# A change to a kernel

A Trainium2 kernel in raw Bass. Each change is traced through the code before it is run; then its result is given, and at the end why.

## The inputs

The reference program's inputs, by name, type and shape:

~~~text
x: float32 [4, 512, 512]
ctx_2048: float32 [4, 512, 512]
L0_ffn_Wr: float32 [512, 8]
L0_ffn_Wg: float32 [8, 512, 512]
L0_ffn_Wu: float32 [8, 512, 512]
L0_ffn_Wd: float32 [8, 512, 512]
~~~

## The kernel

This version passes the check below. Parts that the changes do not touch are left out, as marked.

~~~python
from contextlib import ExitStack
import concourse.bass as bass
from concourse import mybir
F32 = mybir.dt.float32
F32R = mybir.dt.float32r
BF16 = mybir.dt.bfloat16
I32 = mybir.dt.int32
U32 = mybir.dt.uint32
ALU = mybir.AluOpType
ACT = mybir.ActivationFunctionType
AX_X = mybir.AxisListType.X
ds = bass.ds
P = 128
B, S, D = 4, 512, 512
E, F, TOPK = 8, 512, 2
KC = D // P
TB = S // P
NT = B * TB
LN_EPS = 1e-5
FP8_MAX, ACT_EPS, W_EPS = 448.0, 1e-4, 1e-6
CAP = B * S + P
ZROW = E * CAP
NTILE = (TOPK * B * S + E * (P - 1)) // P
NFULL = TOPK * B * S // P
FLIGHT = 8
T_PAR, T_WREADY, T_ROW, T_PAD, T_FREE, T_LAST, T_LOW, T_TILES, T_END = 0, 40, 80, 120, 128, 136, 138, 139, 140
EXP_MASK = 0x7F800000
MIN_NORMAL = 2.0 ** -6
ROUND_AT = 1.5 * 2.0 ** 20
class Chain:
    def __init__(self, eng, sem, per, i):
        self.eng, self.sem, self.per, self.start, self.n = eng, sem, per, i * per, 0
    def add(self, ins):
        ins.then_inc(self.sem, 1)
        self.n += 1
    def sync(self):
        self.eng.wait_ge(self.sem, self.start + self.n)
    def sync_alone(self, wait_alone):
        wait_alone(self.eng, self.sem, self.start + self.n)
    def link(self, ins):
        self.add(ins)
        self.sync()
    def close(self):
        assert self.n == self.per, (self.n, self.per)
def xattn_moe(nc, x, ctx_in, Wr, Wg, Wu, Wd, out):
    with ExitStack() as ctx:
        def sb(name, shape, dt):
            return ctx.enter_context(nc.sbuf_tensor(name, shape, dt))
        def sem(name):
            return ctx.enter_context(nc.semaphore(name))
        x1 = sb("x1", [P, NT, D], F32)
        wsplit = sb("wsplit", [P, 2, 3, 2, KC, F], F32R)
        wraw = sb("wraw", [P, 2, KC, F], F32)
        cxq = sb("cxq", [P, 2 * TB, D], F32)
        ctxq = cxq[:, 0:TB, :]
        xq = cxq[:, TB:2 * TB, :]
        magx = sb("magx", [P, 2, D], F32)
        magc = sb("magc", [P, 2, D], F32)
        y2_even = sb("y2_even", [P, TB, D], F32)
        y2T = sb("y2T", [P, 2, KC, P], F32)
# ... lines 61 to 63 left out
        before = sb("before", [P, P], BF16)
# ... lines 65 to 71 left out
        eps = sb("eps", [P, 1], F32)
        stats = sb("stats", [P, 2, TB, 6], F32)
        mv = sb("mv", [P, 2, TB, 2], F32)
        sd = sb("sd", [P, 2, TB], F32)
        rstd = sb("rstd", [P, 2, TB], F32)
        nmr = sb("nmr", [P, 2, TB], F32)
        NB = TB * KC
        xmax = sb("xmax", [P, NB], F32)
        xsc = sb("xsc", [P, NB], F32)
# ... lines 81 to 106 left out
        cT = wsplit[:, 1, 0, :, :, :]
        y2 = (y2_even, wraw[:, 1, :, :])
        rows, hid = magx[:, 0, :], magx[:, 1, :]
        sg, yt = magc[:, 0, :], magc[:, 1, :]
        rT, hT = xT[:, 0, :, :, :], xT[:, 1, :, :, :]
        zero = xq[:, 0, :]
        blank = wsplit[:, 0, 2, 1, 0, :].bitcast(F32)
        fetch_buf = (wraw[:, :, :, :].rearrange("p s k f -> p (s k) f"), cxq)
        spare = ctxq[:, :, :].rearrange("p t d -> p (t d)")
        le = spare[:, 0:NTILE * E].rearrange("p (t e) -> p t e", e=E)
        le2 = spare[:, 512:512 + NTILE * E].rearrange("p (t e) -> p t e", e=E)
        over = spare[:, 1024:1024 + E * NT].rearrange("p (e j) -> p e j", j=NT)
        expo = spare[:, 1152:1152 + NT * E].rearrange("p (t e) -> p t e", e=E)
        expo2 = spare[:, 1280:1280 + NT * E].rearrange("p (t e) -> p t e", e=E)
        ohm = spare[:, 1408:1408 + 2 * NT * E].rearrange("p (a e) -> p a e", e=E)
        ps = [ctx.enter_context(nc.psum_tensor(f"ps{i}", [P, 512], F32)) for i in range(8)]
        ps_T, ps_at, ps_yT, ps_small = ps[0:4], ps[4:6], (ps[6], ps[3]), ps[7]
        ps_g, ps_u, ps_y, ps_hT, ps_rT = ps[0], ps[1], ps[4], ps[5], ps[2]
        grouped = nc.dram_tensor("grouped", [ZROW + P, D], F32, kind="Internal").ap()
        results = nc.dram_tensor("results", [NTILE * P, D], F32, kind="Internal").ap()
        x_rows = x.rearrange("b s d -> (b s) d")
        out_rows = out.rearrange("b s d -> (b s) d")
        weights = (Wg, Wu, Wd)
        x_loaded, ctx_loaded, wr_loaded = sem("x_loaded"), sem("ctx_loaded"), sem("wr_loaded")
        masks_ready, consts_ready, pool_set = sem("masks_ready"), sem("consts_ready"), sem("pool_set")
        dve_const = sem("dve_const")
        ctx_maxed, ctx_max_all, ctx_scaled = sem("ctx_maxed"), sem("ctx_max_all"), sem("ctx_scaled")
        x_scaled, ctx_quant, x_quant = sem("x_scaled"), sem("ctx_quant"), sem("x_quant")
        ln1_var, ln1_sd, ln1_ready, ln1_done = sem("ln1_var"), sem("ln1_sd"), sem("ln1_ready"), sem("ln1_done")
        ctx_biased, ctx_rounded, ctx_ready = sem("ctx_biased"), sem("ctx_rounded"), sem("ctx_ready")
        x_biased, x_rounded, xq_ready = sem("x_biased"), sem("x_rounded"), sem("xq_ready")
        cT_formed, cT_high, cT_low = sem("cT_formed"), sem("cT_high"), sem("cT_low")
        xT_formed, xT_high, xT_low = sem("xT_formed"), sem("xT_high"), sem("xT_low")
        attn_done, x1_ready = sem("attn_done"), sem("x1_ready")
        ln2_var, ln2_sd, ln2_ready, y2_ready = sem("ln2_var"), sem("ln2_sd"), sem("ln2_ready"), sem("y2_ready")
        yT_formed, yT_ready, logits_done = sem("yT_formed"), sem("yT_ready"), sem("logits_done")
        chosen, ranks_done, slots_ready = sem("chosen"), sem("ranks_done"), sem("slots_ready")
        scattered = sem("scattered")
        w_loaded = [sem("w_loaded0"), sem("w_loaded1")]
# ... lines 146 to 161 left out
        def wait_alone(eng, sem_, value):
            eng.wait_ge(sem_, value)
            eng.sem_inc(waited, 1)
        def table_value(eng, column, low, high=NTILE):
            return eng.value_load(tab[0:1, column:column + 1], min_val=low, max_val=high)
        block = ctx.enter_context(nc.Block())
        @block.sync
        def _(sp):
            def load_x(b):
                sp.dma_start(x1[:, TB * b:TB * b + TB, :],
                             x_rows[S * b:S * b + S, :].rearrange("(t p) d -> p t d", p=P)).then_inc(x_loaded, 16)
            def load_ctx(b):
                sp.dma_start(ctxq[:, :, :], ctx_in[b].rearrange("(t p) d -> p t d", p=P)).then_inc(ctx_loaded, 16)
            load_ctx(0)
            load_x(0)
            sp.dma_start(wr[:, :, :], Wr.rearrange("(k p) e -> p k e", p=P)).then_inc(wr_loaded, 16)
            for b in range(1, B):
                sp.wait_ge(x_loaded, 16 * b)
                load_x(b)
            for b in range(1, B):
                sp.wait_ge(cT_formed, TB * b)
                load_ctx(b)
                sp.wait_ge(blank_ready, 1)
                part = NTILE // (B - 1)
                sp.dma_start(results[(b - 1) * part * P:b * part * P, :].rearrange("(t p) d -> p t d", p=P),
                             blank.unsqueeze(1).broadcast_to([P, part, D])).then_inc(results_cleared, 16)
            sp.wait_ge(zero_ready, 1)
            sp.dma_start(grouped[ZROW:ZROW + P, :], zero).then_inc(padded, 16)
            sp.wait_ge(pads_ready, 1)
            for e in range(E):
                pad = sp.value_load(tab[0:1, T_PAD + e:T_PAD + e + 1], min_val=0, max_val=ZROW - P)
                sp.dma_start(grouped[ds(pad, P), :], zero).then_inc(padded, 16)
            sp.wait_ge(padded, 16 * (E + 1))
            sp.wait_ge(table_ready, 1)
            sp.wait_ge(scattered, 16 * 2 * NT)
            def load_rows(t):
                row = sp.value_load(tab[0:1, ds(T_ROW + t, 1)], min_val=0, max_val=ZROW)
                sp.dma_start(rows, grouped[ds(row, P), :]).then_inc(rows_loaded, 16)
            def store_result(t):
                sp.wait_ge(yt_ready, t + 1)
                sp.dma_start(results[ds(t * P, P), :], yt).then_inc(yt_stored, 16)
            load_rows(0)
            sp.wait_ge(rT_formed, 1)
            load_rows(1)
            sp.wait_ge(rT_formed, 2)
            load_rows(2)
            sp.wait_ge(results_cleared, 16 * (B - 1))
            def rows_and_result(t):
                sp.wait_ge(rT_formed, t + 2)
                load_rows(t + 2)
                store_result(t - 1)
            tiles_ = table_value(sp, T_TILES, NFULL)
            with sp.Fori(1, NFULL - 1) as t:
                rows_and_result(t)
            with sp.Fori(NFULL - 1, NTILE - 1) as t:
                with sp.If(t + 1 < tiles_):
                    rows_and_result(t)
            store_result(table_value(sp, T_LAST, NFULL - 2, NTILE - 2))
            store_result(table_value(sp, T_LAST + 1, NFULL - 1, NTILE - 1))
            with sp.Fori(0, NT) as i:
                sp.wait_ge(row_ready, i + 1)
                sp.dma_start(out_rows[ds(i * P, P), :],
                             x1[:, ds(i, 1), :].rearrange("p a d -> p (a d)")).then_inc(out_stored, 16)
            sp.wait_ge(out_stored, 16 * NT)
        @block.gpsimd
        def _(pool):
# ... lines 228 to 237 left out
            def load_weights(e, m, stage):
                src = weights[m][ds(e, 1)].rearrange("a (k p) f -> p (a k) f", p=P)
                pool.dma_start(wraw[:, stage, :, :], src).then_inc(w_loaded[stage], 16)
# ... lines 241 to 251 left out
            def ctx_max(b):
                pool.wait_ge(ctx_maxed, b + 1)
                nc.gpsimd.partition_all_reduce(cmax[:, :], cmaxp[:, :], P,
                                               bass.bass_isa.ReduceOp.max).then_inc(ctx_max_all, 1)
            def quantise_x(b, j):
                pool.wait_ge(x_scaled, b + 1)
                for k in range(KC):
                    v = xq[:, j, k * P:(k + 1) * P]
                    last = nc.gpsimd.tensor_scalar(v, v, xinv[:, KC * j + k:KC * j + k + 1], 1.0, ALU.mult, ALU.mult)
                last.then_inc(x_quant, 1)
            def round_off(b, j, buf, mag, biased, rounded):
                pool.wait_ge(biased, TB * b + j + 1)
                nc.gpsimd.tensor_tensor(buf[:, j, :], buf[:, j, :], mag[:, j % 2, :], ALU.subtract).then_inc(rounded, 1)
            def quantisation(b):
                ctx_max(b)
                for j in range(TB):
                    round_off(b, j, ctxq, magc, ctx_biased, ctx_rounded)
                    quantise_x(b, j)
                for j in range(TB):
                    round_off(b, j, xq, magx, x_biased, x_rounded)
            def scatter(b):
                pool.wait_ge(slots_ready, b + 1)
                for j in range(TB):
                    for c in range(2):
                        nc.gpsimd.indirect_dma_start(
                            grouped[:, :], bass.IndirectOffsetOnAxis(ap=slot_i[:, j, c:c + 1], axis=0),
                            y2[b % 2][:, j, :], None).then_inc(scattered, 16)
            load_weights(0, 0, 0)
            split_weights(0, 0, 0, 0, 0, None)
# ... lines 281 to 321 left out
            expert(E - 1, 1, 12, 9, 35, 0, False)
            def fetch(i, which, fetched):
                nc.gpsimd.indirect_dma_start(
                    fetch_buf[i // FLIGHT][:, i % FLIGHT, :], None, results[:, :],
                    bass.IndirectOffsetOnAxis(ap=yrow_i[:, i, which:which + 1], axis=0)).then_inc(fetched, 16)
            pool.wait_ge(mix_ready, 1)
            wait_alone(pool, yt_stored, table_value(pool, T_LOW, NFULL // 2) * 16)
# ... lines 329 to 335 left out
                fetch(i, 1, fetched_high[i % FLIGHT])
        @block.scalar
        def _(act):
            def ln1_deviation(b):
                act.wait_ge(ln1_var, b + 1)
                nc.scalar.activation(sd[:, 0, :], mv[:, 0, :, 1], ACT.Sqrt, bias=eps[:, :]).then_inc(ln1_sd, 1)
            def normalise(b, which, ready, out_, done):
                act.wait_ge(ready, b + 1)
                for j in range(TB):
                    nc.scalar.activation(out_[:, j, :], x1[:, TB * b + j, :], ACT.Identity, bias=nmr[:, which, j:j + 1],
                                         scale=rstd[:, which, j:j + 1]).then_inc(done, 1)
            def ln1(b):
                if b > 0:
                    act.wait_ge(xT_formed, TB * b)
                normalise(b, 0, ln1_ready, xq, ln1_done)
            def ln2(b):
                if b >= 2:
                    act.wait_ge(scattered, 32 * TB * (b - 1))
                normalise(b, 1, ln2_ready, y2[b % 2], y2_ready)
            def ln2_deviation(b):
                act.wait_ge(ln2_var, b + 1)
                nc.scalar.activation(sd[:, 1, :], mv[:, 1, :, 1], ACT.Sqrt, bias=eps[:, :]).then_inc(ln2_sd, 1)
            def scale_blocks(b, j, buf, factors, before_, count_before_, after_):
                act.wait_ge(before_, count_before_)
                for k in range(KC):
                    v = buf[:, j, k * P:(k + 1) * P]
                    last = nc.scalar.activation(v, v, ACT.Copy, scale=factors[:, KC * j + k:KC * j + k + 1])
                last.then_inc(after_, 1)
            def quantise_ctx(b, j):
                scale_blocks(b, j, ctxq, cinv, ctx_scaled, b + 1, ctx_quant)
            def dequantise(b):
                for j in range(TB):
                    scale_blocks(b, j, ctxq, csc, ctx_rounded, TB * b + j + 1, ctx_ready)
                for j in range(TB):
                    scale_blocks(b, j, xq, xsc, x_rounded, TB * b + j + 1, xq_ready)
            def high_parts(b):
                for k in range(KC):
                    act.wait_ge(cT_formed, KC * b + k + 1)
                    nc.scalar.activation(cT[:, 0, k, :], ps_T[k][:, :], ACT.Copy).then_inc(cT_high, 1)
                for j in range(TB):
                    act.wait_ge(xT_formed, TB * b + j + 1)
                    nc.scalar.activation(xT[:, j, 0, :, :], ps_T[j][:, :].rearrange("p (k c) -> p k c", c=P),
                                         ACT.Copy).then_inc(xT_high, 1)
            def transposed_y2(b, j):
                act.wait_ge(yT_formed, TB * b + j + 1)
                nc.scalar.activation(y2T[:, j % 2, :, :], ps_yT[j % 2][:, :].rearrange("p (k c) -> p k c", c=P),
                                     ACT.Copy).then_inc(yT_ready, 1)
            act.wait_ge(consts_ready, 1)
            ln1_deviation(0)
            ln1(0)
            for j in range(TB):
                quantise_ctx(0, j)
            ln1_deviation(1)
            dequantise(0)
            for b in range(B):
                high_parts(b)
                if b + 1 < B:
                    ln1(b + 1)
                if b >= 1:
                    ln2(b - 1)
                for j in range(TB):
                    if b >= 1:
                        transposed_y2(b - 1, j)
                    if b + 1 < B:
                        quantise_ctx(b + 1, j)
                if b + 2 < B:
                    ln1_deviation(b + 2)
                if b + 1 < B:
                    dequantise(b + 1)
                ln2_deviation(b)
            ln2(B - 1)
            for j in range(TB):
                transposed_y2(B - 1, j)
            act.wait_ge(exp_in, 1)
            nc.scalar.activation(expo2, expo, ACT.Exp).then_inc(exp_done, 1)
            def high_rows(t):
                act.wait_ge(rT_formed, t + 1)
                nc.scalar.activation(rT[:, 0, :, :], ps_rT[:, :].rearrange("p (k c) -> p k c", c=P),
                                     ACT.Copy).then_inc(rT_high, 1)
            def silu(t):
                act.wait_ge(up_done, 2 * t + 1)
                nc.scalar.activation(sg, ps_g[:, :], ACT.Silu).then_inc(silu_done, 1)
            def high_hid(t):
                act.wait_ge(hT_formed, t + 1)
                nc.scalar.activation(hT[:, 0, :, :], ps_hT[:, :].rearrange("p (k c) -> p k c", c=P),
                                     ACT.Copy).then_inc(hT_high, 1)
            def result(t, first=False):
                act.wait_ge(tiles_done, t + 2)
                if not first:
                    act.wait_ge(yt_stored, 16 * t)
                nc.scalar.activation(yt, ps_y[:, :], ACT.Copy).then_inc(yt_ready, 1)
            high_rows(0)
# ... lines 428 to 434 left out
            def tile(t):
                act.wait_ge(hid_ready, t)
                silu(t)
                high_rows(t + 1)
                result(t - 1)
                high_hid(t)
            tiles_ = table_value(act, T_TILES, NFULL)
            with act.Fori(2, NFULL) as t:
                tile(t)
            with act.Fori(NFULL, NTILE) as t:
                with act.If(t < tiles_):
                    tile(t)
            result(table_value(act, T_LAST + 1, NFULL - 1, NTILE - 1))
        @block.vector
        def _(dve):
            V = nc.vector
# ... lines 451 to 453 left out
            c.add(V.tensor_copy(alt[:, :], alti[:, :]))
            c.add(V.memset(eps[:, :], LN_EPS))
            c.add(V.memset(cum[:, TB, :], 0.0))
            c.sync()
            c.add(V.tensor_scalar(rev[:, :], io[:, 0:E], -1.0, float(E), ALU.mult, ALU.add))
            c.add(V.tensor_scalar(cape[:, :], io[:, 0:E], float(CAP), None, ALU.mult))
            c.add(V.memset(small[:, 0, :], 0.0))
            c.close()
            c.sync()
            V.memset(small[:, 1, :], 0.0).then_inc(consts_ready, 1)
            V.memset(blank, 0.0).then_inc(blank_ready, 1)
            def tiles(ap):
                return ap.unsqueeze(2).broadcast_to([P, TB, E])
            def experts(ap, n=TB):
                return ap.unsqueeze(1).broadcast_to([P, n, E])
            def block_max(out_, buf):
                return V.tensor_reduce(out_[:, :], buf[:, :, :].rearrange("p t (k c) -> p (t k) c", c=P), AX_X, ALU.max,
                                       apply_absolute_value=True)
            def ln_stats(c, which, b, j):
                c.add(V.bn_stats(stats[:, which, j, :], x1[:, TB * b + j, :]))
            def ln_aggregate(c, which, var_ready):
                c.sync()
                for j in range(TB):
                    last = V.bn_aggr(mv[:, which, j, :], stats[:, which, j, :])
                    if j < TB - 1:
                        c.add(last)
                last.then_inc(var_ready, 1)
            def ln_scale(c, which, sd_sem, b, ready):
                dve.wait_ge(sd_sem, b + 1)
                c.link(V.reciprocal(rstd[:, which, :], sd[:, which, :]))
                V.scalar_tensor_tensor(nmr[:, which, :], mv[:, which, :, 0], -1.0, rstd[:, which, :],
                                       ALU.mult, ALU.mult).then_inc(ready, 1)
            def scales(c, maxima, scale, inv, floor, ready):
                c.link(V.tensor_scalar(maxima[:, :], maxima[:, :], floor, None, ALU.max))
                c.add(V.tensor_scalar(scale[:, :], maxima[:, :], 1.0 / FP8_MAX, None, ALU.mult))
                c.link(V.reciprocal(inv[:, :], maxima[:, :]))
                V.tensor_scalar(inv[:, :], inv[:, :], FP8_MAX, None, ALU.mult).then_inc(ready, 1)
            def ln1_stats(c, b):
                dve.wait_ge(x_loaded, 16 * (b + 1))
                for j in range(TB):
                    ln_stats(c, 0, b, j)
                ln_aggregate(c, 0, ln1_var)
            def maxima(c, b):
                dve.wait_ge(ctx_loaded, 16 * (b + 1))
                block_max(cmaxp, ctxq).then_inc(ctx_maxed, 1)
                dve.wait_ge(ln1_done, TB * (b + 1))
                c.link(block_max(xmax, xq))
                dve.wait_ge(ctx_max_all, b + 1)
                scales(c, cmax, csc, cinv, W_EPS, ctx_scaled)
                scales(c, xmax, xsc, xinv, ACT_EPS, x_scaled)
            def to_grid(c, b, j, buf, mag, quantised, rounded, biased):
                v, m = buf[:, j, :], mag[:, j % 2, :]
                dve.wait_ge(quantised, TB * b + j + 1)
                if TB * b + j >= 2:
                    dve.wait_ge(rounded, TB * b + j - 1)
                c.link(V.tensor_scalar(m.bitcast(U32), v.bitcast(U32), EXP_MASK, None, ALU.bitwise_and))
                c.link(V.tensor_scalar(m, m, MIN_NORMAL, ROUND_AT, ALU.max, ALU.mult))
                V.tensor_tensor(v, v, m, ALU.add).then_inc(biased, 1)
            def ctx_to_grid(c, b, j):
                to_grid(c, b, j, ctxq, magc, ctx_quant, ctx_rounded, ctx_biased)
            def x_to_grid(c, b, j):
                to_grid(c, b, j, xq, magx, x_quant, x_rounded, x_biased)
            NL1, NL2, NQ = 4 + 3 + 1, 4 + 3 + 1, 1 + 3 + 3 + 2 * 2 * TB
            def low_ctx(b):
                for k in range(KC):
                    dve.wait_ge(cT_high, KC * b + k + 1)
                    V.tensor_tensor(cT[:, 1, k, :], ps_T[k][:, :], cT[:, 0, k, :].bitcast(F32),
                                    ALU.subtract).then_inc(cT_low, 1)
            def low_x(b):
                for j in range(TB):
                    dve.wait_ge(xT_high, TB * b + j + 1)
                    V.tensor_tensor(xT[:, j, 1, :, :], ps_T[j][:, :].rearrange("p (k c) -> p k c", c=P),
                                    xT[:, j, 0, :, :].bitcast(F32), ALU.subtract).then_inc(xT_low, 1)
            def add_attention(a, b, j):
                dve.wait_ge(attn_done, TB * b + j + 1)
                V.tensor_tensor(x1[:, TB * b + j, :], ps_at[j % 2][:, :], x1[:, TB * b + j, :],
                                ALU.add).then_inc(x1_ready, 1)
                dve.wait_ge(x1_ready, TB * b + j + 1)
                ln_stats(a, 1, b, j)
            NR = 27
            def choose(r, b):
                dve.wait_ge(logits_done, b + 1)
                r.add(V.tensor_copy(rl[:, :, :], ps_small[:, 0:TB * E].rearrange("p (t e) -> p t e", e=E)))
                r.add(V.tensor_copy(cum[:, 0, :], cum[:, TB, :]))
                r.sync()
                src = rl
                for n in range(2):
                    r.link(V.tensor_reduce(top[:, n, :], src[:, :, :], AX_X, ALU.max))
                    r.link(V.tensor_tensor(eq[:, :, :], src[:, :, :], tiles(top[:, n, :]), ALU.is_equal))
                    r.link(V.tensor_tensor(eq[:, :, :], eq[:, :, :], experts(rev[:, :]), ALU.mult))
                    r.link(V.tensor_reduce(pick[:, n, :], eq[:, :, :], AX_X, ALU.max))
                    r.link(V.tensor_tensor(oh[:, n, :, :], experts(rev[:, :]), tiles(pick[:, n, :]), ALU.is_equal))
                    if n == 0:
                        r.link(V.scalar_tensor_tensor(rl2[:, :, :], oh[:, 0, :, :], -3.0e38, rl[:, :, :], ALU.mult, ALU.add))
                        src = rl2
                r.link(V.tensor_tensor(selb[:, :, :], oh[:, 0, :, :], oh[:, 1, :, :], ALU.add))
                for j in range(TB):
                    last = V.tensor_tensor(cum[:, j + 1, :], cum[:, j, :], selb[:, j, :], ALU.add)
                    if j < TB - 1:
                        r.link(last)
                last.then_inc(chosen, 1)
            def give_slots(r, b):
                for n in range(2):
                    r.add(V.tensor_copy(oh_all[:, n, TB * b:TB * b + TB, :], oh[:, n, :, :]))
                r.add(V.tensor_copy(lg_all[:, TB * b:TB * b + TB, :], rl[:, :, :]))
                r.add(V.tensor_copy(m_all[:, TB * b:TB * b + TB], top[:, 0, :]))
                dve.wait_ge(ranks_done, b + 1)
                r.link(V.tensor_tensor(place[:, :, :], ps_small[:, TB * E:2 * TB * E].rearrange("p (t e) -> p t e", e=E),
                                       experts(cape[:, :]), ALU.add))
                for n in range(2):
                    r.link(V.tensor_tensor(eq[:, :, :], oh[:, n, :, :], place[:, :, :], ALU.mult))
                    r.link(V.tensor_reduce(slot[:, :, n], eq[:, :, :], AX_X, ALU.add))
                r.add(V.tensor_copy(slot_all[:, TB * b:TB * b + TB, :], slot[:, :, :]))
                if b > 0:
                    dve.wait_ge(scattered, 32 * TB * b)
                V.tensor_copy(slot_i[:, :, :], slot[:, :, :]).then_inc(slots_ready, 1)
                r.close()
            def first_layernorm(b):
                c = Chain(dve, dve_l, NL1, b)
                ln1_stats(c, b)
                return c
            first = first_layernorm(0)
            ln_scale(first, 0, ln1_sd, 0, ln1_ready)
            c = Chain(dve, dve_q, NQ, 0)
            maxima(c, 0)
            first = first_layernorm(1)
            for j in range(TB):
                ctx_to_grid(c, 0, j)
            ln_scale(first, 0, ln1_sd, 1, ln1_ready)
            for j in range(TB):
                x_to_grid(c, 0, j)
            c.close()
            second = None
            for b in range(B):
                low_ctx(b)
                if b >= 1:
                    ln_scale(second, 1, ln2_sd, b - 1, ln2_ready)
                    second.close()
                    r = Chain(dve, dve_r, NR, b - 1)
                low_x(b)
                if b + 2 < B:
                    first = first_layernorm(b + 2)
                second = Chain(dve, dve_a, NL2, b)
                if b + 1 < B:
                    c = Chain(dve, dve_q, NQ, b + 1)
                    maxima(c, b + 1)
                    ctx_to_grid(c, b + 1, 0)
                    ctx_to_grid(c, b + 1, 1)
                if b + 2 < B:
                    ln_scale(first, 0, ln1_sd, b + 2, ln1_ready)
                    first.close()
                if b >= 1 and b + 1 < B:
                    choose(r, b - 1)
                if b + 1 < B:
                    ctx_to_grid(c, b + 1, 2)
                    ctx_to_grid(c, b + 1, 3)
                for j in range(TB):
                    add_attention(second, b, j)
                    if b + 1 < B:
                        x_to_grid(c, b + 1, j)
                    if b >= 1 and b + 1 < B and j == 1:
                        give_slots(r, b - 1)
                ln_aggregate(second, 1, ln2_var)
                if b + 1 < B:
                    c.close()
            ln_scale(second, 1, ln2_sd, B - 1, ln2_ready)
            second.close()
            choose(r, B - 2)
            give_slots(r, B - 2)
            V.memset(zero, 0.0).then_inc(zero_ready, 1)
            r = Chain(dve, dve_r, NR, B - 1)
            choose(r, B - 1)
            give_slots(r, B - 1)
            n_rows, n_tiles, upto, base = (count[:, i, :] for i in range(4))
            t = Chain(dve, dve_t, 33, 0)
            dve.wait_ge(counts_done, 1)
            t.link(V.tensor_copy(n_rows, ps_small[:, 0:E]))
            t.link(V.tensor_tensor(tabf[:, T_PAD:T_PAD + E], n_rows, cape[:, :], ALU.add))
            V.tensor_copy(tab[:, T_PAD:T_PAD + E], tabf[:, T_PAD:T_PAD + E]).then_inc(pads_ready, 1)
# ... lines 633 to 658 left out
            t.link(V.tensor_copy(tabf[:, T_LOW:T_TILES + 1], upto[:, E - 2:E]))
            for lo, n in ((T_PAR, NTILE), (T_WREADY, NTILE), (T_ROW, NTILE)):
                t.link(V.tensor_copy(tab[:, lo:lo + n], tabf[:, lo:lo + n]))
            V.tensor_copy(tab[:, T_FREE:T_END], tabf[:, T_FREE:T_END]).then_inc(table_ready, 1)
# ... lines 663 to 693 left out
            def low_rows(t):
                dve.wait_ge(rT_high, t + 1)
                V.tensor_tensor(rT[:, 1, :, :], ps_rT[:, :].rearrange("p (k c) -> p k c", c=P),
                                rT[:, 0, :, :].bitcast(F32), ALU.subtract).then_inc(rT_low, 1)
            def gate(t):
                dve.wait_ge(up_done, 2 * t + 2)
                dve.wait_ge(silu_done, t + 1)
                V.tensor_tensor(hid, ps_u[:, :], sg, ALU.mult).then_inc(hid_ready, 1)
            def low_hid(t):
                dve.wait_ge(hT_high, t + 1)
                V.tensor_tensor(hT[:, 1, :, :], ps_hT[:, :].rearrange("p (k c) -> p k c", c=P),
                                hT[:, 0, :, :].bitcast(F32), ALU.subtract).then_inc(hT_low, 1)
# ... lines 706 to 709 left out
            def tile(t):
                gate(t)
                low_rows(t + 1)
                low_hid(t)
# ... lines 714 to 716 left out
            with dve.Fori(NFULL, NTILE) as t:
                with dve.If(t < tiles_):
                    tile(t)
            def mix(buf, i, s, which, done):
                xi = x1[:, ds(i, 1), :].rearrange("p a d -> p (a d)")
                V.scalar_tensor_tensor(xi, buf[:, ds(s, 1), :].rearrange("p a d -> p (a d)"), wmix[:, which, ds(i, 1)],
                                       xi, ALU.mult, ALU.add).then_inc(done, 1)
            dve.wait_ge(mix_ready, 1)
            dve.wait_ge(fetched_low, 16 * NT)
# ... lines 726 to 729 left out
            for g, buf in enumerate(fetch_buf):
                for s in range(FLIGHT):
                    dve.wait_ge(fetched_high[s], 16 * (g + 1))
                    mix(buf, g * FLIGHT + s, s, 1, row_ready)
        @block.tensor
        def _(pe):
            def transposes(b):
                for k in range(KC):
                    pe.wait_ge(ctx_ready, TB * (b + 1))
                    if b > 0:
                        pe.wait_ge(xT_low, TB * b)
                    for j in range(TB):
                        last = nc.tensor.transpose(ps_T[k][:, j * P:(j + 1) * P], ctxq[:, j, k * P:(k + 1) * P],
                                                   ident[:, :])
                    last.then_inc(cT_formed, 1)
                for j in range(TB):
                    pe.wait_ge(xq_ready, TB * b + j + 1)
                    pe.wait_ge(cT_low, KC * b + j + 1)
                    for k in range(KC):
                        last = nc.tensor.transpose(ps_T[j][:, k * P:(k + 1) * P], xq[:, j, k * P:(k + 1) * P],
                                                   ident[:, :])
                    last.then_inc(xT_formed, 1)
            def attention(b, j):
                pe.wait_ge(xT_low, TB * b + j + 1)
                if TB * b + j >= 2:
                    pe.wait_ge(x1_ready, TB * b + j - 1)
                n = 0
                for k in range(KC):
                    for xp, cp in ((0, 0), (0, 1), (1, 0)):
                        last = nc.tensor.matmul(ps_at[j % 2][:, :], xT[:, j, xp, k, :], cT[:, cp, k, :],
                                                start=(n == 0), stop=(n == 3 * KC - 1))
                        n += 1
                last.then_inc(attn_done, 1)
            def router(b, turned):
                def turn(j):
                    pe.wait_ge(y2_ready, TB * b + j + 1)
                    if j == 1:
                        pe.wait_ge(xT_low, TB * (turned + 1))
                    for k in range(KC):
                        last = nc.tensor.transpose(ps_yT[j % 2][:, k * P:(k + 1) * P], y2[b % 2][:, j, k * P:(k + 1) * P],
                                                   ident[:, :])
                    last.then_inc(yT_formed, 1)
                turn(0)
                for j in range(TB):
                    if j + 1 < TB:
                        turn(j + 1)
                    pe.wait_ge(yT_ready, TB * b + j + 1)
                    for k in range(KC):
                        last = nc.tensor.matmul(ps_small[:, j * E:(j + 1) * E], y2T[:, j % 2, k, :], wr[:, k, :],
                                                start=(k == 0), stop=(k == KC - 1))
                last.then_inc(logits_done, 1)
            def ranks(b):
                pe.wait_ge(chosen, b + 1)
                nc.tensor.matmul(ps_small[:, TB * E:2 * TB * E], before[:, :], selb[:, :, :].rearrange("p t e -> p (t e)"),
                                 start=True, stop=False)
                nc.tensor.matmul(ps_small[:, TB * E:2 * TB * E], ones[:, :], cum[:, 0:TB, :].rearrange("p t e -> p (t e)"),
                                 start=False, stop=True).then_inc(ranks_done, 1)
            pe.wait_ge(masks_ready, 2)
            pe.wait_ge(wr_loaded, 16)
            for b in range(B):
                transposes(b)
                if b >= 1 and b + 1 < B:
                    if b >= 2:
                        pe.wait_ge(slots_ready, b - 1)
                    router(b - 1, b)
                attention(b, 0)
                if b >= 1 and b + 1 < B:
                    ranks(b - 1)
                for j in range(1, TB):
                    attention(b, j)
            for b in (B - 2, B - 1):
                pe.wait_ge(slots_ready, b)
                router(b, B - 1)
                ranks(b)
            pe.wait_ge(slots_ready, B)
            nc.tensor.matmul(ps_small[:, 0:E], ones[:, :], cum[:, TB, :], start=True, stop=True).then_inc(counts_done, 1)
            def turn_rows(t):
                pe.wait_ge(rows_loaded, 16 * (t + 1))
                for k in range(KC):
                    last = nc.tensor.transpose(ps_rT[:, k * P:(k + 1) * P], rows[:, k * P:(k + 1) * P], ident[:, :])
                return last
            def expert_of(t):
                return pe.value_load(tab[0:1, ds(T_PAR + t, 1)], min_val=0, max_val=1)
            def gate_up(t):
                slot_ = expert_of(t)
                ready = pe.value_load(tab[0:1, ds(T_WREADY + t, 1)], min_val=1, max_val=E)
                pe.wait_ge(w_ready, ready)
                pe.wait_ge(rT_low, t + 1)
                for m, bank in ((0, ps_g), (1, ps_u)):
                    n = 0
                    for k in range(KC):
                        for xp, wp in ((0, 0), (0, 1), (1, 0)):
                            last = nc.tensor.matmul(bank[:, :], rT[:, xp, k, :], wsplit[:, ds(slot_, 1), m, wp, k, :],
                                                    start=(n == 0), stop=(n == 3 * KC - 1))
                            n += 1
                    last.then_inc(up_done, 1)
            def down(t, first=False):
                slot_ = expert_of(t)
                pe.wait_ge(hT_low, t + 1)
                if not first:
                    pe.wait_ge(yt_ready, t)
                n = 0
                for k in range(KC):
                    for hp, wp in ((0, 0), (0, 1), (1, 0)):
                        last = nc.tensor.matmul(ps_y[:, :], hT[:, hp, k, :], wsplit[:, ds(slot_, 1), 2, wp, k, :],
                                                start=(n == 0), stop=(n == 3 * KC - 1))
                        n += 1
                last.then_inc(tiles_done, 1)
            def turn_hid(t):
                pe.wait_ge(hid_ready, t + 1)
                for k in range(KC):
                    last = nc.tensor.transpose(ps_hT[:, k * P:(k + 1) * P], hid[:, k * P:(k + 1) * P], ident[:, :])
                last.then_inc(hT_formed, 1)
            pe.wait_ge(table_ready, 1)
            turn_rows(0).then_inc(rT_formed, 1)
            nc.tensor.matmul(ps_small[:, 0:E], ones[:, :], cum[:, TB, :], start=True, stop=True).then_inc(tiles_done, 1)
            gate_up(0)
            turn_rows(1).then_inc(rT_formed, 1)
# ... lines 848 to 853 left out
            def tile(t):
                gate_up(t)
                turn_rows(t + 1).then_inc(rT_formed, 1)
                down(t - 1)
                turn_hid(t)
# ... lines 859 to 865 left out
_INS = ['x', 'ctx_2048', 'L0_ffn_Wr', 'L0_ffn_Wg', 'L0_ffn_Wu', 'L0_ffn_Wd']
_OUTS = [((4, 512, 512), 'float32')]
def kernel(**inputs):
# ... lines 869 to 874 left out
    for name in _INS:
        a = _np.ascontiguousarray(inputs[name])
        arrays[f"in_{name}_dram"] = a
        args.append(nc.dram_tensor(f"in_{name}_dram", a.shape, _mybir.dt.from_np(a.dtype), kind="ExternalInput").ap())
    for i, (shape, dtype) in enumerate(_OUTS):
        dt = _mybir.dt.from_np(_np.dtype(dtype))
        args.append(nc.dram_tensor(f"out_{i}_dram", shape, dt, kind="ExternalOutput").ap())
# ... lines 882 to 885 left out
~~~

## The check

Each version is built for the chip and then run in the instruction-level simulator with its race detector on. The run must end, and the outputs must be finite and agree with the reference within bounds. A version can fail by a data race, a semaphore race, a deadlock, NaN or inf, wrong values, a read of memory that it has not written, or a refusal by the build. The simulator fills memory that was never written with NaN and refuses most reads of bytes that still belong to an earlier tile.

## Change 1, to the kernel above

~~~diff
--- before.py
+++ after.py
@@ -16,6 +16,7 @@
 KC = D // P
 TB = S // P
 NT = B * TB
+HB = TB // 2
 LN_EPS = 1e-5
 FP8_MAX, ACT_EPS, W_EPS = 448.0, 1e-4, 1e-6
 CAP = B * S + P
@@ -120,8 +121,10 @@
         expo2 = spare[:, 1280:1280 + NT * E].rearrange("p (t e) -> p t e", e=E)
         ohm = spare[:, 1408:1408 + 2 * NT * E].rearrange("p (a e) -> p a e", e=E)
         ps = [ctx.enter_context(nc.psum_tensor(f"ps{i}", [P, 512], F32)) for i in range(8)]
-        ps_T, ps_at, ps_yT, ps_small = ps[0:4], ps[4:6], (ps[6], ps[3]), ps[7]
+        ps_T, ps_at, ps_small = ps[0:4], ps[4:6], ps[7]
         ps_g, ps_u, ps_y, ps_hT, ps_rT = ps[0], ps[1], ps[4], ps[5], ps[2]
+        def turned_in(j):
+            return (ps[6], ps_at[0], ps[6], ps_T[3])[j]
         grouped = nc.dram_tensor("grouped", [ZROW + P, D], F32, kind="Internal").ap()
         results = nc.dram_tensor("results", [NTILE * P, D], F32, kind="Internal").ap()
         x_rows = x.rearrange("b s d -> (b s) d")
@@ -339,22 +342,25 @@
             def ln1_deviation(b):
                 act.wait_ge(ln1_var, b + 1)
                 nc.scalar.activation(sd[:, 0, :], mv[:, 0, :, 1], ACT.Sqrt, bias=eps[:, :]).then_inc(ln1_sd, 1)
-            def normalise(b, which, ready, out_, done):
-                act.wait_ge(ready, b + 1)
-                for j in range(TB):
-                    nc.scalar.activation(out_[:, j, :], x1[:, TB * b + j, :], ACT.Identity, bias=nmr[:, which, j:j + 1],
-                                         scale=rstd[:, which, j:j + 1]).then_inc(done, 1)
+            def normalise(which, x_tile, j, out_, done):
+                nc.scalar.activation(out_[:, j, :], x1[:, x_tile, :], ACT.Identity, bias=nmr[:, which, j:j + 1],
+                                     scale=rstd[:, which, j:j + 1]).then_inc(done, 1)
             def ln1(b):
+                act.wait_ge(ln1_ready, b + 1)
                 if b > 0:
                     act.wait_ge(xT_formed, TB * b)
-                normalise(b, 0, ln1_ready, xq, ln1_done)
-            def ln2(b):
-                if b >= 2:
+                for j in range(TB):
+                    normalise(0, TB * b + j, j, xq, ln1_done)
+            def ln2(b, half):
+                act.wait_ge(ln2_ready, 2 * b + half + 1)
+                if b >= 2 and half == 0:
                     act.wait_ge(scattered, 32 * TB * (b - 1))
-                normalise(b, 1, ln2_ready, y2[b % 2], y2_ready)
-            def ln2_deviation(b):
-                act.wait_ge(ln2_var, b + 1)
-                nc.scalar.activation(sd[:, 1, :], mv[:, 1, :, 1], ACT.Sqrt, bias=eps[:, :]).then_inc(ln2_sd, 1)
+                for j in range(HB * half, HB * half + HB):
+                    normalise(1, TB * b + j, j, y2[b % 2], y2_ready)
+            def ln2_deviation(b, half):
+                act.wait_ge(ln2_var, 2 * b + half + 1)
+                nc.scalar.activation(sd[:, 1, HB * half:HB * half + HB], mv[:, 1, HB * half:HB * half + HB, 1],
+                                     ACT.Sqrt, bias=eps[:, :]).then_inc(ln2_sd, 1)
             def scale_blocks(b, j, buf, factors, before_, count_before_, after_):
                 act.wait_ge(before_, count_before_)
                 for k in range(KC):
@@ -363,22 +369,23 @@
                 last.then_inc(after_, 1)
             def quantise_ctx(b, j):
                 scale_blocks(b, j, ctxq, cinv, ctx_scaled, b + 1, ctx_quant)
-            def dequantise(b):
+            def dequantise_ctx(b):
                 for j in range(TB):
                     scale_blocks(b, j, ctxq, csc, ctx_rounded, TB * b + j + 1, ctx_ready)
-                for j in range(TB):
-                    scale_blocks(b, j, xq, xsc, x_rounded, TB * b + j + 1, xq_ready)
-            def high_parts(b):
+            def dequantise_x(b, j):
+                scale_blocks(b, j, xq, xsc, x_rounded, TB * b + j + 1, xq_ready)
+            def high_ctx(b):
                 for k in range(KC):
                     act.wait_ge(cT_formed, KC * b + k + 1)
                     nc.scalar.activation(cT[:, 0, k, :], ps_T[k][:, :], ACT.Copy).then_inc(cT_high, 1)
+            def high_x(b):
                 for j in range(TB):
                     act.wait_ge(xT_formed, TB * b + j + 1)
                     nc.scalar.activation(xT[:, j, 0, :, :], ps_T[j][:, :].rearrange("p (k c) -> p k c", c=P),
                                          ACT.Copy).then_inc(xT_high, 1)
             def transposed_y2(b, j):
                 act.wait_ge(yT_formed, TB * b + j + 1)
-                nc.scalar.activation(y2T[:, j % 2, :, :], ps_yT[j % 2][:, :].rearrange("p (k c) -> p k c", c=P),
+                nc.scalar.activation(y2T[:, j % 2, :, :], turned_in(j)[:, :].rearrange("p (k c) -> p k c", c=P),
                                      ACT.Copy).then_inc(yT_ready, 1)
             act.wait_ge(consts_ready, 1)
             ln1_deviation(0)
@@ -386,25 +393,44 @@
             for j in range(TB):
                 quantise_ctx(0, j)
             ln1_deviation(1)
-            dequantise(0)
+            dequantise_ctx(0)
+            dequantise_x(0, 0)
+            dequantise_x(0, 1)
+            high_ctx(0)
+            dequantise_x(0, 2)
+            dequantise_x(0, 3)
             for b in range(B):
-                high_parts(b)
+                high_x(b)
                 if b + 1 < B:
                     ln1(b + 1)
                 if b >= 1:
-                    ln2(b - 1)
-                for j in range(TB):
-                    if b >= 1:
+                    ln2(b - 1, 1)
+                for j in range(TB):
+                    if b >= 1 and j >= HB:
                         transposed_y2(b - 1, j)
                     if b + 1 < B:
                         quantise_ctx(b + 1, j)
                 if b + 2 < B:
                     ln1_deviation(b + 2)
                 if b + 1 < B:
-                    dequantise(b + 1)
-                ln2_deviation(b)
-            ln2(B - 1)
-            for j in range(TB):
+                    dequantise_ctx(b + 1)
+                    dequantise_x(b + 1, 0)
+                    ln2_deviation(b, 0)
+                    dequantise_x(b + 1, 1)
+                    ln2(b, 0)
+                    high_ctx(b + 1)
+                    dequantise_x(b + 1, 2)
+                    for j in range(HB):
+                        transposed_y2(b, j)
+                    dequantise_x(b + 1, 3)
+                    ln2_deviation(b, 1)
+            ln2_deviation(B - 1, 0)
+            ln2(B - 1, 0)
+            ln2_deviation(B - 1, 1)
+            for j in range(HB):
+                transposed_y2(B - 1, j)
+            ln2(B - 1, 1)
+            for j in range(HB, TB):
                 transposed_y2(B - 1, j)
             act.wait_ge(exp_in, 1)
             nc.scalar.activation(expo2, expo, ACT.Exp).then_inc(exp_done, 1)
@@ -471,18 +497,25 @@
                                        apply_absolute_value=True)
             def ln_stats(c, which, b, j):
                 c.add(V.bn_stats(stats[:, which, j, :], x1[:, TB * b + j, :]))
-            def ln_aggregate(c, which, var_ready):
+            def ln_aggregate(c, which, lo, n, var_ready):
                 c.sync()
-                for j in range(TB):
+                for j in range(lo, lo + n):
                     last = V.bn_aggr(mv[:, which, j, :], stats[:, which, j, :])
-                    if j < TB - 1:
+                    if j < lo + n - 1:
                         c.add(last)
                 last.then_inc(var_ready, 1)
-            def ln_scale(c, which, sd_sem, b, ready):
-                dve.wait_ge(sd_sem, b + 1)
-                c.link(V.reciprocal(rstd[:, which, :], sd[:, which, :]))
-                V.scalar_tensor_tensor(nmr[:, which, :], mv[:, which, :, 0], -1.0, rstd[:, which, :],
+            def ln_scale(c, which, lo, n, ready):
+                r_ = rstd[:, which, lo:lo + n]
+                c.link(V.reciprocal(r_, sd[:, which, lo:lo + n]))
+                V.scalar_tensor_tensor(nmr[:, which, lo:lo + n], mv[:, which, lo:lo + n, 0], -1.0, r_,
                                        ALU.mult, ALU.mult).then_inc(ready, 1)
+            def ln1_scale(c, b):
+                dve.wait_ge(ln1_sd, b + 1)
+                ln_scale(c, 0, 0, TB, ln1_ready)
+                c.close()
+            def ln2_scale(c, b, half):
+                dve.wait_ge(ln2_sd, 2 * b + half + 1)
+                ln_scale(c, 1, HB * half, HB, ln2_ready)
             def scales(c, maxima, scale, inv, floor, ready):
                 c.link(V.tensor_scalar(maxima[:, :], maxima[:, :], floor, None, ALU.max))
                 c.add(V.tensor_scalar(scale[:, :], maxima[:, :], 1.0 / FP8_MAX, None, ALU.mult))
@@ -492,7 +525,7 @@
                 dve.wait_ge(x_loaded, 16 * (b + 1))
                 for j in range(TB):
                     ln_stats(c, 0, b, j)
-                ln_aggregate(c, 0, ln1_var)
+                ln_aggregate(c, 0, 0, TB, ln1_var)
             def maxima(c, b):
                 dve.wait_ge(ctx_loaded, 16 * (b + 1))
                 block_max(cmaxp, ctxq).then_inc(ctx_maxed, 1)
@@ -513,7 +546,7 @@
                 to_grid(c, b, j, ctxq, magc, ctx_quant, ctx_rounded, ctx_biased)
             def x_to_grid(c, b, j):
                 to_grid(c, b, j, xq, magx, x_quant, x_rounded, x_biased)
-            NL1, NL2, NQ = 4 + 3 + 1, 4 + 3 + 1, 1 + 3 + 3 + 2 * 2 * TB
+            NL1, NL2, NQ = TB + 3 + 1, TB + 2 + 2, 1 + 3 + 3 + 2 * 2 * TB
             def low_ctx(b):
                 for k in range(KC):
                     dve.wait_ge(cT_high, KC * b + k + 1)
@@ -573,21 +606,21 @@
                 ln1_stats(c, b)
                 return c
             first = first_layernorm(0)
-            ln_scale(first, 0, ln1_sd, 0, ln1_ready)
+            ln1_scale(first, 0)
             c = Chain(dve, dve_q, NQ, 0)
             maxima(c, 0)
             first = first_layernorm(1)
             for j in range(TB):
                 ctx_to_grid(c, 0, j)
-            ln_scale(first, 0, ln1_sd, 1, ln1_ready)
+            ln1_scale(first, 1)
             for j in range(TB):
                 x_to_grid(c, 0, j)
             c.close()
+            low_ctx(0)
             second = None
             for b in range(B):
-                low_ctx(b)
                 if b >= 1:
-                    ln_scale(second, 1, ln2_sd, b - 1, ln2_ready)
+                    ln2_scale(second, b - 1, 1)
                     second.close()
                     r = Chain(dve, dve_r, NR, b - 1)
                 low_x(b)
@@ -597,28 +630,34 @@
                 if b + 1 < B:
                     c = Chain(dve, dve_q, NQ, b + 1)
                     maxima(c, b + 1)
-                    ctx_to_grid(c, b + 1, 0)
-                    ctx_to_grid(c, b + 1, 1)
+                    for j in range(TB):
+                        ctx_to_grid(c, b + 1, j)
                 if b + 2 < B:
-                    ln_scale(first, 0, ln1_sd, b + 2, ln1_ready)
-                    first.close()
+                    ln1_scale(first, b + 2)
                 if b >= 1 and b + 1 < B:
                     choose(r, b - 1)
-                if b + 1 < B:
-                    ctx_to_grid(c, b + 1, 2)
-                    ctx_to_grid(c, b + 1, 3)
-                for j in range(TB):
+                for j in range(HB):
                     add_attention(second, b, j)
                     if b + 1 < B:
                         x_to_grid(c, b + 1, j)
-                    if b >= 1 and b + 1 < B and j == 1:
-                        give_slots(r, b - 1)
-                ln_aggregate(second, 1, ln2_var)
+                ln_aggregate(second, 1, 0, HB, ln2_var)
+                if b + 1 == B:
+                    ln2_scale(second, b, 0)
+                    choose(r, b - 1)
+                elif b >= 1:
+                    give_slots(r, b - 1)
+                for j in range(HB, TB):
+                    add_attention(second, b, j)
+                    if b + 1 < B:
+                        x_to_grid(c, b + 1, j)
+                    if b + 1 < B and j == HB:
+                        ln2_scale(second, b, 0)
+                ln_aggregate(second, 1, HB, HB, ln2_var)
                 if b + 1 < B:
                     c.close()
-            ln_scale(second, 1, ln2_sd, B - 1, ln2_ready)
+                    low_ctx(b + 1)
+            ln2_scale(second, B - 1, 1)
             second.close()
-            choose(r, B - 2)
             give_slots(r, B - 2)
             V.memset(zero, 0.0).then_inc(zero_ready, 1)
             r = Chain(dve, dve_r, NR, B - 1)
@@ -760,24 +799,21 @@
                                                 start=(n == 0), stop=(n == 3 * KC - 1))
                         n += 1
                 last.then_inc(attn_done, 1)
-            def router(b, turned):
-                def turn(j):
+            def router(b, half):
+                first, second_ = HB * half, HB * half + 1
+                for j in (first, second_):
                     pe.wait_ge(y2_ready, TB * b + j + 1)
-                    if j == 1:
-                        pe.wait_ge(xT_low, TB * (turned + 1))
                     for k in range(KC):
-                        last = nc.tensor.transpose(ps_yT[j % 2][:, k * P:(k + 1) * P], y2[b % 2][:, j, k * P:(k + 1) * P],
+                        last = nc.tensor.transpose(turned_in(j)[:, k * P:(k + 1) * P], y2[b % 2][:, j, k * P:(k + 1) * P],
                                                    ident[:, :])
                     last.then_inc(yT_formed, 1)
-                turn(0)
-                for j in range(TB):
-                    if j + 1 < TB:
-                        turn(j + 1)
+                for j in (first, second_):
                     pe.wait_ge(yT_ready, TB * b + j + 1)
                     for k in range(KC):
                         last = nc.tensor.matmul(ps_small[:, j * E:(j + 1) * E], y2T[:, j % 2, k, :], wr[:, k, :],
                                                 start=(k == 0), stop=(k == KC - 1))
-                last.then_inc(logits_done, 1)
+                if half == 1:
+                    last.then_inc(logits_done, 1)
             def ranks(b):
                 pe.wait_ge(chosen, b + 1)
                 nc.tensor.matmul(ps_small[:, TB * E:2 * TB * E], before[:, :], selb[:, :, :].rearrange("p t e -> p (t e)"),
@@ -788,19 +824,21 @@
             pe.wait_ge(wr_loaded, 16)
             for b in range(B):
                 transposes(b)
-                if b >= 1 and b + 1 < B:
-                    if b >= 2:
-                        pe.wait_ge(slots_ready, b - 1)
-                    router(b - 1, b)
                 attention(b, 0)
-                if b >= 1 and b + 1 < B:
+                if b >= 1:
+                    pe.wait_ge(xT_low, TB * (b + 1))
+                    router(b - 1, 1)
+                attention(b, 1)
+                if b >= 1:
                     ranks(b - 1)
-                for j in range(1, TB):
-                    attention(b, j)
-            for b in (B - 2, B - 1):
-                pe.wait_ge(slots_ready, b)
-                router(b, B - 1)
-                ranks(b)
+                attention(b, 2)
+                attention(b, 3)
+                if b >= 1:
+                    pe.wait_ge(slots_ready, b)
+                pe.wait_ge(x1_ready, TB * b + 3)
+                router(b, 0)
+            router(B - 1, 1)
+            ranks(B - 1)
             pe.wait_ge(slots_ready, B)
             nc.tensor.matmul(ps_small[:, 0:E], ones[:, :], cum[:, TB, :], start=True, stop=True).then_inc(counts_done, 1)
             def turn_rows(t):
~~~

### Trace

1. The hunks in order.
- Constants: `HB = 2`.
- PSUM map: `ps_yT` goes away and `turned_in(j)` gives ps[6], ps_at[0] (ps[4]), ps[6], ps_T[3] for j = 0..3.
- ACT helpers: `normalise` is called per tile, `ln2` and `ln2_deviation` take a half, and `ln2_ready`, `ln2_var`, `ln2_sd` count to 2b+half+1. `dequantise` splits into `dequantise_ctx` and `dequantise_x`; `high_parts` splits into `high_ctx` and `high_x`.
- ACT schedule: the prologue takes `high_ctx(0)`. Trip b ends with the next batch's dequantisation, the first half of `ln2(b)`, `high_ctx(b + 1)` and `transposed_y2(b, 0..1)`.
- DVE helpers: `ln_aggregate` and `ln_scale` take a range, and NL2 becomes TB+2+2.
- DVE schedule: `low_ctx(b + 1)` moves to the end of trip b; `ln2_scale`, `choose` and `give_slots` move.
- PE: `router(b, half)` replaces `router(b, turned)`. Its half 1 runs after `attention(b + 1, 0)`, and its half 0 at the end of trip b.

2. Chain counts. For `second`: four `ln_stats` adds, one add in each of two aggregates (n = 2), and one link in each of two `ln2_scale` calls give 4+2+2 = 8 = NL2. For `first`: 4+3+1 = 8 = NL1, and `ln1_scale` closes it. No assertion fires in `close()` for these two. NQ keeps its body of 1+3+3+16 = 23.

3. New PSUM use on the first trip. Does the transpose into ps_at[0] for y2 tile 1 overwrite an attention sum still to be read? Before `router(0, 0)`, PE runs `pe.wait_ge(x1_ready, TB * b + 3)`, so x1_ready >= 3, which is `add_attention(0, 2)`, the last reader of ps_at[0] in batch 0. That wait orders the read first. ps[6] is unused by attention, so tile 0 is safe on the first trip.

4. Prologue, as to progress. ACT issues `dequantise_ctx(0)` (ctx_ready 4), `dequantise_x(0, 0)` and `(0, 1)`, then `high_ctx(0)` waiting for cT_formed 1..4. PE in `transposes(0)` needs only ctx_ready >= 4 for these, so cT_formed reaches 4 and cT_high follows. DVE gets to `low_ctx(0)` after `x_to_grid(0, 3)`, which waits for x_quant 4 and x_rounded 2; the rounding on Pool needs only x_biased. PE's x transposes then wait for cT_low 1..4 and xq_ready 1..4, and ACT gives the last two of the latter after `high_ctx(0)`. Progress holds, and xT_formed reaches 4.

5. Trip b = 0 up to the layer norm. ACT: `high_x(0)`, `ln1(1)`, four `quantise_ctx(1, j)`, `ln1_deviation(2)`, `dequantise_ctx(1)`, `dequantise_x(1, 0)`. DVE: `low_x(0)` raises xT_low to 4, then the statistics of batch 2, `maxima(1)` (ctx_loaded 32, which SP issues after cT_formed 4; ln1_done 8), four `ctx_to_grid(1, j)`, `ln1_scale(first, 2)`, then `add_attention(0, 0)`, `x_to_grid(1, 0)`, `add_attention(0, 1)`, `x_to_grid(1, 1)`. PE runs `attention(0, 0..3)` with x1_ready waits of 1 and 2 for j = 2, 3, so these meet. DVE aggregates half 0 and ln2_var becomes 1. Would its next `x_to_grid(1, 2)` stall? It needs x_quant 7 and x_rounded 5, and x_rounded 5 only needs x_biased 5, already given. `ln2_scale(second, 0, 0)` then waits for ln2_sd >= 1, given by ACT's `ln2_deviation(0, 0)`, which sits after `dequantise_x(1, 0)` (x_rounded 5). No cycle there.

6. ACT goes on: `dequantise_x(1, 1)` needs x_rounded 6, which follows x_biased 6; `ln2(0, 0)` needs ln2_ready >= 1, and y2_ready reaches 2. So ACT arrives at `high_ctx(1)`, whose first instruction is `act.wait_ge(cT_formed, KC * b + k + 1)` with b = 1, k = 0: cT_formed >= 5.

7. Who can raise cT_formed to 5? The only increment is `last.then_inc(cT_formed, 1)` in `transposes(b)`; `transposes(0)` gave exactly 4. The fifth belongs to `transposes(1)`, at the head of PE's trip b = 1. What stands before it in PE's stream? The end of trip 0: `pe.wait_ge(x1_ready, 3)` and `router(0, 0)`. The call has the indentation of the loop body, so it is inside the loop.

8. Inside `router(0, 0)`: `for j in (first, second_)` with j = 0, 1 waits for y2_ready 1 and 2 (met) and transposes, taking yT_formed to 2. The second loop then has `pe.wait_ge(yT_ready, TB * b + j + 1)`, that is yT_ready >= 1. The only increment of yT_ready is in ACT's `transposed_y2`. On trip 0 the line `if b >= 1 and j >= HB` skips it, so the first call is in the tail: `for j in range(HB): transposed_y2(b, j)`, which comes after `high_ctx(b + 1)` and `dequantise_x(b + 1, 2)`.

9. The cycle therefore is: ACT sits at cT_formed >= 5, before `transposed_y2(0, 0)`; PE sits at yT_ready >= 1, before `transposes(1)`. Can either be passed by reordering? The Trainium skill's TensorE page lets only LDWEIGHTS be pulled ahead and keeps matmuls in program order, and ScalarE's queue is strict FIFO. A wait in raw code also stays where it is written. yT_ready is 0 and cT_formed is 4, and no other engine increments either in the printed lines; the left-out lines in the sync and scalar setup precede the loops or belong to Pool, DVE and the expert phase.

10. Does the old code confirm that the edge is new? There `high_parts(b + 1)` began the next ACT trip, and the router ran on PE after `transposes(b)`, with `transposed_y2(b - 1, j)` following `high_parts(b)`. Both sides had transposes first. Now PE puts router half 0 ahead of `transposes(b + 1)` while ACT keeps `high_ctx(b + 1)` ahead of the copies, so the two orders contradict each other.

11. Could a race be met earlier, within trip 0? y2T is first written by the blocked copy. `low_ctx(1)` waits for cT_high 5, never given. y2_even is written by `ln2(0, 0)` for the first time. mv and sd halves: ACT reads mv tiles 0..1 after ln2_var 1, while DVE later writes tiles 2..3, disjoint columns. rstd and nmr halves are guarded by ln2_ready. xq is rewritten by `ln1(1)` only after `act.wait_ge(xT_formed, 4)`. Nothing unordered appears before the stall.

12. Operand legality: `sd[:, 1, 0:2]` and `mv[:, 1, 0:2, 1]` are [P, 2] on both sides, and the ps_at[0] target is a full 512-column fp32 bank. SBUF does not grow. No refusal is seen.

13. Weighing: the printed lines give a certain two-engine cycle on the first batch on every schedule, before any routing slot is computed. Later doubts, such as bank reuse of ps_T[3] or slots_ready counts, lie behind it and are never reached. The forecast is a deadlock between PE at yT_ready >= 1 and ACT at cT_formed >= 5.

Verdict before the run: it deadlocks (chance of passing: 2 in 100).

### Result

The version deadlocked.

~~~text
DeadlockException: Deadlock detected!
simulate(): machine quiescent with 73 timeline(s) still parked — deadlock:
  core 0 I-1235: parked on SemWait { wait: SyncWait { sync_type: semaphore, id: 123, ant_name: Some("cT_formed"), wait_mode: sem_ge_imm, wait_value: Some(5), wait_reg: None }, receive_overhead_ns: 8 }
  core 0 I-1843: parked on SemWait { wait: SyncWait { sync_type: semaphore, id: 124, ant_name: Some("cT_high"), wait_mode: sem_ge_imm, wait_value: Some(5), wait_reg: None }, receive_overhead_ns: 7 }
[cut]
~~~

## Trying a fix

Step 9 of the trace found this cycle. The message's cT_formed wait for 5 is `high_ctx(1)` on ACT; its cT_high wait for 5 is `low_ctx(1)` on DVE, stalled behind it. The copies that raise yT_ready must precede `high_ctx(b + 1)`.

~~~diff
--- before.py
+++ after.py
@@ -419,8 +419,8 @@
                     dequantise_x(b + 1, 1)
                     ln2(b, 0)
+                    for j in range(HB):
+                        transposed_y2(b, j)
                     high_ctx(b + 1)
                     dequantise_x(b + 1, 2)
-                    for j in range(HB):
-                        transposed_y2(b, j)
                     dequantise_x(b + 1, 3)
                     ln2_deviation(b, 1)
~~~

`ln2(b, 0)` feeds the two transposes, the copies raise yT_ready, and PE can finish `router(b, 0)` and start `transposes(b + 1)`. The copies now also wait for slots_ready b and x1_ready 4b+3, but DVE reaches both without `high_ctx(b + 1)`. Bank reuse and chain counts hold in the printed lines. The main risk is Pool's left-out schedule, because y2's odd buffer in wraw is now written one trip earlier. A pass is likely. Chance of passing: 82 in 100.

The patched version passed the check.

The run confirms that the batches, the router and the expert phase now finish under the check; the patched version was not run on a chip. The patch cures the fault. ACT gives up reaching `high_ctx(b + 1)` before the copies; PE's order stays as the change wrote it. Issuing the context transposes ahead of `router(b, 0)` on PE is another place to mend. The forecast's worry about Pool rested on left-out lines.

## Why change 1 failed

The deciding rule comes from the code: each engine passes its own waits in written order, so two engines stop for good when each holds, behind its own wait, the increment that the other needs.

Before the change, PE ran `transposes(b)` before `router(b - 1, b)`, and ACT ran `high_parts(b)` before `transposed_y2(b - 1, j)`. The two orders agreed.

A chip would hang too, since the Trainium skill's page on debugging hangs names unsatisfiable semaphore waits as a cause; not run there.

The trace in hindsight. Steps 7 to 9 decided it.

Step 4 is false in "the rounding on Pool needs only x_biased". Step 5 is false in "x_rounded 5 only needs x_biased 5". Pool's `quantisation(b)` first runs all four `round_off` calls on `ctxq` and all four `quantise_x`. So `x_rounded` 1 also lies behind `ctx_biased` 4 and `x_scaled` 1, and `x_rounded` 5 behind `ctx_biased` 8 and `x_scaled` 2. DVE supplies these earlier, so progress stands.

Step 9 is false in "left-out lines in the sync": the sync block has none, and the scalar block's lie in the expert phase. That step leaned partly on unseen lines.

The doubts that step 13 set aside on `ps_T[3]` and `slots_ready` lay behind the stall. The patched version reaches those lines and passed the check.

To carry over. When work is moved across a loop boundary on one engine, write each engine's waits and increments in issue order, for the first trip, for each later trip whose branches differ and for the tail. Then check that no circle of two or more engines forms in which each holds, behind its own wait, the increment that the next one needs. Here, with PE's `router(b, 0)` ahead of `transposes(b + 1)`, ACT's `transposed_y2(b, 0)` and `transposed_y2(b, 1)` had to come ahead of `high_ctx(b + 1)`.
